# A change to a kernel

A Trainium2 kernel in Tile for eight cores. Each change is traced through the code before it is run; then its result is given, and at the end why.

## The reference

~~~python
import numpy as np
import jax
import jax.numpy as jnp
def _softmax(x, axis=-1):
    return jax.nn.softmax(x, axis=axis)
def _gelu(x):
    return jax.nn.gelu(x, approximate=True)
def _silu(x):
    return jax.nn.silu(x)
def _sigmoid(x):
    return jax.nn.sigmoid(x)
def _layernorm(x, axis=-1, eps=1e-05):
    m = jnp.mean(x, axis=axis, keepdims=True)
    v = jnp.var(x, axis=axis, keepdims=True)
    return (x - m) / jnp.sqrt(v + eps)
def _scatter_add(tgt, idx, src, axis=0):
    return tgt.at[idx].add(src)
def _segment_sum(src, seg, n):
    return jax.ops.segment_sum(src, seg, n)
kernel_name = 'mk_xattn_seq_d1_seqx_r2_40f633'
def setup_float32(seed: int=0):
    np.random.seed(seed)
    _w = jnp.asarray
    def _rec_inputs():
        import jax
        import jax.numpy as jnp
        _rk = jax.random.key(0)
        x = -0.000719 + 1.001 * jax.random.normal(jax.random.fold_in(_rk, 1), (2, 2048, 640), jnp.float32)
        _lenS = 2048 - jax.random.randint(jax.random.fold_in(_rk, 7), (2,), 0, max(1, 2048 // 4) + 1, jnp.int32)
        _lenS2 = 154 - jax.random.randint(jax.random.fold_in(_rk, 8), (2,), 0, max(1, 154 // 4) + 1, jnp.int32)
        _ctx_2048P = jax.random.normal(jax.random.fold_in(_rk, 11), (2, 16, 1024), jnp.float32)
        _ctx_2048c = jax.random.dirichlet(jax.random.fold_in(_rk, 511), 0.3 * jnp.ones((16,), jnp.float32), (2, 154))
        _ctx_2048t = jnp.einsum('bsk,bkd->bsd', _ctx_2048c, _ctx_2048P)
        _ctx_2048t = _ctx_2048t * jax.lax.rsqrt(jnp.mean(jnp.square(_ctx_2048t)) + 1e-12) * 0.953939
        ctx_2048 = 0.00257118 + 0.99863 * (_ctx_2048t + 0.3 * jax.random.normal(jax.random.fold_in(_rk, 611), (2, 154, 1024), jnp.float32))
        fside_S_0 = jax.random.uniform(jax.random.fold_in(_rk, 12), (2048,), jnp.float32, 0.0, 0.999706)
        return (x, ctx_2048, fside_S_0)
    x, ctx_2048, fside_S_0 = _rec_inputs()
    def _L0_xattn_setup():
        import jax, jax.numpy as jnp
        import numpy as np
        HEADS = 20
        NUM_TOKENS = 4
        IP_SCALE = 1.0
        SEM_SCALE = 0.5
        RESCALE = 1.0
        EPS = 1e-12
        def _l2norm(x, axis=-1):
            n = jnp.sqrt(jnp.sum(x * x, axis=axis, keepdims=True))
            return x / jnp.maximum(n, EPS)
        key = jax.random.key(0)
        ks = jax.random.split(key, 10)
        B, S, C = (2, 512, 640)
        T, E = (81, 1024)
        inp = {'hidden_states': jax.random.normal(ks[0], (B, S, C), jnp.float32), 'encoder_hidden_states': jax.random.normal(ks[1], (B, T, E), jnp.float32), 'spatial_mask': jax.random.uniform(ks[2], (S,), jnp.float32), 'W_q': jax.random.normal(ks[3], (C, C), jnp.float32) * C ** (-0.5), 'W_k': jax.random.normal(ks[4], (E, C), jnp.float32) * E ** (-0.5), 'W_v': jax.random.normal(ks[5], (E, C), jnp.float32) * E ** (-0.5), 'W_k_ip': jax.random.normal(ks[6], (E, C), jnp.float32) * E ** (-0.5), 'W_v_ip': jax.random.normal(ks[7], (E, C), jnp.float32) * E ** (-0.5), 'W_out': jax.random.normal(ks[8], (C, C), jnp.float32) * C ** (-0.5), 'b_out': jnp.zeros((C,), jnp.float32)}
        return inp
    _L0_xattn_all = _L0_xattn_setup()
    _L0_xattn_in = {k: v for k, v in _L0_xattn_all.items() if k in ('W_q', 'W_k', 'W_v', 'W_k_ip', 'W_v_ip', 'W_out', 'b_out')}
    del _L0_xattn_all
    return {'x': x, 'ctx_2048': ctx_2048, 'fside_S_0': fside_S_0, 'L0_xattn_W_q': _L0_xattn_in['W_q'], 'L0_xattn_W_k': _L0_xattn_in['W_k'], 'L0_xattn_W_v': _L0_xattn_in['W_v'], 'L0_xattn_W_k_ip': _L0_xattn_in['W_k_ip'], 'L0_xattn_W_v_ip': _L0_xattn_in['W_v_ip'], 'L0_xattn_W_out': _L0_xattn_in['W_out'], 'L0_xattn_b_out': _L0_xattn_in['b_out']}
def reference_float32(x, ctx_2048, fside_S_0, L0_xattn_W_q, L0_xattn_W_k, L0_xattn_W_v, L0_xattn_W_k_ip, L0_xattn_W_v_ip, L0_xattn_W_out, L0_xattn_b_out):
    import jax
    import jax.numpy as jnp
    def _L0_xattn_ref(hidden_states, encoder_hidden_states, spatial_mask, W_q, W_k, W_v, W_k_ip, W_v_ip, W_out, b_out):
        import jax, jax.numpy as jnp
        import numpy as np
        HEADS = 20
        NUM_TOKENS = 4
        IP_SCALE = 1.0
        SEM_SCALE = 0.5
        RESCALE = 1.0
        EPS = 1e-12
        def _l2norm(x, axis=-1):
            n = jnp.sqrt(jnp.sum(x * x, axis=axis, keepdims=True))
            return x / jnp.maximum(n, EPS)
        B, S, C = hidden_states.shape
        H = HEADS
        Dh = C // H
        attn_scale = Dh ** (-0.5)
        residual = hidden_states
        text_ehs = encoder_hidden_states[:, :-NUM_TOKENS]
        ip_ehs = encoder_hidden_states[:, -NUM_TOKENS:]
        def heads(x):
            return x.reshape(B, -1, H, Dh).transpose(0, 2, 1, 3)
        q = heads(hidden_states @ W_q)
        k_t = heads(text_ehs @ W_k)
        v_t = heads(text_ehs @ W_v)
        scores_t = jnp.einsum('bhsd,bhtd->bhst', q, k_t) * attn_scale
        probs_t = jax.nn.softmax(scores_t, axis=-1)
        text_out = jnp.einsum('bhst,bhtd->bhsd', probs_t, v_t)
        text_out = text_out.transpose(0, 2, 1, 3).reshape(B, S, C)
        k_ip = heads(ip_ehs @ W_k_ip)
        v_ip = heads(ip_ehs @ W_v_ip)
        attn_scores = jnp.einsum('bhsd,bhnd->bhsn', q, k_ip) * attn_scale
        qsem = jnp.einsum('bhst,bte->bhse', probs_t, text_ehs)
        qsem = _l2norm(qsem)
        ip_n = _l2norm(ip_ehs)
        sem = jnp.einsum('bhse,bne->bhsn', qsem, ip_n)
        sem = jax.lax.stop_gradient(sem)
        fused = attn_scores + SEM_SCALE * sem
        probs_ip = jax.nn.softmax(fused, axis=-1)
        probs_ip = probs_ip * spatial_mask[None, None, :, None]
        ip_out = jnp.einsum('bhsn,bhnd->bhsd', probs_ip, v_ip)
        ip_out = ip_out.transpose(0, 2, 1, 3).reshape(B, S, C)
        out = text_out + IP_SCALE * ip_out
        out = out @ W_out + b_out
        out = out + residual
        return out / RESCALE
    x = _L0_xattn_ref(x, ctx_2048, fside_S_0, L0_xattn_W_q, L0_xattn_W_k, L0_xattn_W_v, L0_xattn_W_k_ip, L0_xattn_W_v_ip, L0_xattn_W_out, L0_xattn_b_out)
    return x
_drawn_inputs = setup_float32
def setup_float32(seed=0):
    import zlib
    import numpy as np
    out = dict(_drawn_inputs(seed))
    spreads = {'L0_xattn_b_out': (0.0, 0.1)}
    factors = {}
    for name, (base, spread) in spreads.items():
        noise = np.random.default_rng([zlib.crc32(name.encode()), seed]).standard_normal(out[name].shape)
        drawn = base * np.exp(spread * noise) if base else spread * noise
        out[name] = jnp.asarray(drawn.astype(out[name].dtype))
    for name, factor in factors.items():
        out[name] = (out[name] * factor).astype(out[name].dtype)
    return out
def setup_inputs():
    return {k: jnp.asarray(v).astype(jnp.bfloat16) for k, v in setup_float32(0).items()}
def reference(**inputs):
    out = reference_float32(**{k: v.astype(jnp.float32) for k, v in inputs.items()})
    return jax.tree.map(lambda v: v.astype(jnp.bfloat16), out)
~~~

## The kernel

This version passes the check below. Lines that stand in the diff are not repeated here, as marked.

~~~python
from concourse import mybir
import concourse.bass as bass
from concourse.libnrt import PhysicalAddress, get_dma_mask_from_physical, logical_to_physical_core_id
F32 = mybir.dt.float32
BF = mybir.dt.bfloat16
AF = mybir.ActivationFunctionType
ALU = mybir.AluOpType
# ... lines 8 to 13 stand in the diff
def input_shard_spec():
    return {
        "x": ("core_a", QUARTER, None),
        "ctx_2048": ("core_a", None, None),
        "fside_S_0": (QUARTER,),
        "L0_xattn_W_k": (None, QUARTER),
        "L0_xattn_W_v": (None, QUARTER),
        "L0_xattn_W_k_ip": (None, QUARTER),
        "L0_xattn_W_v_ip": (None, QUARTER),
    }
def _phys(arm, rank):
    base = arm.logical - arm.logical % 8
    return logical_to_physical_core_id(base + rank, arm.node_id_4, trn_type="TRN2")
def kernel(tc, ins, outs):
    nc = tc.nc
    out = outs[0]
    x = ins["x"].rearrange("b s c -> (b s) c").rearrange("(p k) c -> p k c", k=4)
    ctx = ins["ctx_2048"].rearrange("b t e -> (b t) e")
    out_t = out.rearrange("b s c -> (b s) c").rearrange("(r p k) c -> p r k c", p=128, k=4)
    with (
        tc.sbuf_pool(name="const", bufs=1) as cp,
        tc.sbuf_pool(name="work", bufs=2) as wp,
        tc.sbuf_pool(name="emp", bufs=7) as ep,
        tc.psum_pool(name="psc", bufs=2) as psc,
        tc.psum_pool(name="pgm", bufs=2) as pgm,
# ... lines 39 to 50 stand in the diff
        xs = ct([128, 4, 640], BF, "xs")
        bias = ct([128, 640], BF, "bias")
# ... lines 53 to 77 stand in the diff
        vipt = ct([128, 480], BF, "vipt")
        gbd = ct([128, 128], BF, "gbd")
# ... lines 80 to 124 stand in the diff
        recv = [ct([128, 8, 640], BF, f"recv{i}") for i in range(4)]
        mine = [ct([128, 640], BF, f"mine{i}") for i in range(4)]
        with tc.collective(replica_groups=GROUPS, shared_outs=[kT[:], vm4[:], vl4[:], *[r[:] for r in recv]], sems=5) as cc:
            for arm in tc.SwitchCoreId([ET.Pool]):
                r = arm.logical % 8
                b, q = r // 4, r % 4
                me = _phys(arm, r)
                taken = 0
                transfers = []
                for q2 in range(4):
                    to = _phys(arm, b * 4 + q2)
                    pa = PhysicalAddress.from_phys(to, node_id=arm.node_id_4)
                    free = get_dma_mask_from_physical(me, to) & ~taken
                    es = [e for e in range(16) if free >> e & 1][:4]
                    assert len(es) == 4
                    m = sum(1 << e for e in es)
                    taken |= m
                    def D(ap):
                        return bass.Dst(ap, rid=pa.rid, pnc=pa.pnc, write_sem=cc.sems[4].sem)
                    transfers.append(bass.RemoteDMATransfer(
                        dma_engine_mask=m,
                        pieces=[([kts[:]], [D(kT[32 * q:32 * q + 32])]),
                                ([vms[:]], [D(vm4[:, q, :])]),
                                ([vls[:]], [D(vl4[32 * q:32 * q + 22, :])])],
# ... lines 149 to 329 stand in the diff
                    root = _phys(arm, 0)
                    masks = [get_dma_mask_from_physical(_phys(arm, q), root) for q in range(8)]
                    if r == 0:
                        nc.sync.dma_start(out=out_t[:, 0, i, :], in_=mine[i][:])
                        cc.wait_inc(cc.sems[i], sum(bin(m).count("1") for m in masks[1:]), acquire=[recv[i][:]])
                        nc.sync.dma_start(out=out_t[:, 1:8, i, :], in_=recv[i][:, 1:8, :])
                    else:
# ... lines 337 to 346 stand in the diff
~~~

## The check

Each version is built for the chip and then run in the instruction-level simulator with its race detector on. The run must end, and the outputs must be finite and agree with the reference within bounds. A version can fail by a data race, a semaphore race, a deadlock, NaN or inf, wrong values, a read of memory that it has not written, or a refusal by the build. The simulator fills memory that was never written with NaN and refuses most reads of bytes that still belong to an earlier tile. Tile gives a tile its slot at its first write; tiles of one tag take their slots in the order in which the code first writes them, while other ready work may be reordered; a deadlock over slots is found when the kernel is built.

## Change 1, to the kernel above

~~~diff
--- before.py
+++ after.py
@@ -8,6 +8,7 @@
 AX = mybir.AxisListType
 ET = mybir.EngineType
 EPS2 = 1e-24
+LNS = 2.0 ** 20
 SCALE = 32 ** -0.5
 GROUPS = [list(range(8))]
 QUARTER = ("core_b", "hbm")
@@ -39,12 +40,13 @@
         tc.psum_pool(name="pgl", bufs=1) as pgl,
         tc.psum_pool(name="pvz", bufs=1) as pvz,
         tc.psum_pool(name="pmi", bufs=1) as pmi,
+        tc.manual_schedule(engines={ET.PE, ET.Activation, ET.DVE, ET.Pool, ET.SP}),
     ):
         def ct(shape, dt, name):
             return cp.tile(shape, dt, name=name)
+        V, A, T, P = nc.vector, nc.scalar, nc.tensor, nc.gpsimd
         ctxm = ct([128, 1024], BF, "ctxm")
         ctxl = ct([26, 1024], BF, "ctxl")
-        ctxip = ct([4, 1024], BF, "ctxip")
         wk, wv, wki, wvi = (ct([128, 8, 160], BF, n) for n in ("wk", "wv", "wki", "wvi"))
         wq = ct([128, 5, 640], BF, "wq")
         wout = ct([128, 5, 640], BF, "wout")
@@ -53,25 +55,22 @@
         mask = ct([128, 4], BF, "mask")
         nc.sync.dma_start(out=ctxm[:], in_=ctx[0:128, :])
         nc.scalar.dma_start(out=ctxl[:], in_=ctx[128:154, :])
-        for t, n, eng in ((wk, "L0_xattn_W_k", nc.sync), (wv, "L0_xattn_W_v", nc.scalar),
-                          (wki, "L0_xattn_W_k_ip", nc.sync), (wvi, "L0_xattn_W_v_ip", nc.scalar)):
-            eng.dma_start(out=t[:], in_=ins[n].rearrange("(p k) c -> p k c", k=8))
-        nc.scalar.dma_start(out=ctxip[:], in_=ctx[150:154, :])
+        for t, n in ((wk, "L0_xattn_W_k"), (wv, "L0_xattn_W_v"), (wki, "L0_xattn_W_k_ip"), (wvi, "L0_xattn_W_v_ip")):
+            nc.sync.dma_start(out=t[:], in_=ins[n].rearrange("(p k) c -> p k c", k=8))
         nc.sync.dma_start(out=xs[:], in_=x)
-        nc.scalar.dma_start(out=wq[:], in_=ins["L0_xattn_W_q"].rearrange("(p k) c -> p k c", k=5))
+        nc.sync.dma_start(out=wq[:], in_=ins["L0_xattn_W_q"].rearrange("(p k) c -> p k c", k=5))
+        nc.sync.dma_start(out=mask[:], in_=ins["fside_S_0"].rearrange("(p k) -> p k", k=4))
         wo = ins["L0_xattn_W_out"].rearrange("(j g d) c -> j d g c", j=4, g=5)
         for j in range(4):
             nc.sync.dma_start(out=wout[32 * j:32 * j + 32], in_=wo[j])
         nc.sync.dma_start(out=bias[:], in_=ins["L0_xattn_b_out"][:].partition_broadcast(128))
-        nc.scalar.dma_start(out=mask[:], in_=ins["fside_S_0"].rearrange("(p k) -> p k", k=4))
+        warm = ct([128, 512], BF, "warm")
+        V.memset(warm[:], 0.0)
         ident = ct([128, 128], BF, "ident")
-        nc.gpsimd.memset(ident[:], 0.0)
-        nc.gpsimd.affine_select(out=ident[:], in_=ident[:], compare_op=ALU.not_equal, fill=1.0,
-                                base=0, pattern=[[-1, 128]], channel_multiplier=1)
-        mhalf = ct([128, 20], F32, "mhalf")
-        nc.gpsimd.memset(mhalf[:], -0.5)
+        P.memset(ident[:], 0.0)
+        P.affine_select(out=ident[:], in_=ident[:], compare_op=ALU.not_equal, fill=1.0,
+                        base=0, pattern=[[-1, 128]], channel_multiplier=1)
         ones = ct([128, 1], BF, "ones")
-        nc.vector.memset(ones[:], 1.0)
         kz = ct([128, 5, 4, 128], BF, "kz")
         kbd = ct([128, 5, 128], BF, "kbd")
         kip = ct([128, 5, 16], BF, "kip")
@@ -80,45 +79,73 @@
         bdv = ct([128, 5, 148], BF, "bdv")
         g2ml = ct([128, 32], BF, "g2ml")
         bdone = ct([128, 4], BF, "bdone")
-        nc.gpsimd.memset(kz[:], 0.0)
-        nc.gpsimd.memset(bdv[:], 0.0)
+        vmm = ct([128, 4, 5, 37], BF, "vmm")
+        V.memset(ones[:], 1.0)
         for t in (kbd, kip, vipt, gbd, g2ml, bdone):
-            nc.vector.memset(t[:], 0.0)
+            V.memset(t[:], 0.0)
         for j in range(4):
-            nc.vector.memset(bdone[32 * j:32 * j + 32, j:j + 1], 1.0)
-        vmm = ct([128, 4, 5, 37], BF, "vmm")
-        nc.gpsimd.memset(vmm[:, :, :, 36:37], 1.0)
+            V.memset(bdone[32 * j:32 * j + 32, j:j + 1], 1.0)
+        P.memset(bdv[:], 0.0)
+        P.memset(vmm[:, :, :, 36:37], 1.0)
+        for j in range(4):
+            P.memset(bdv[32 * j:32 * j + 22, :, 37 * j + 36:37 * j + 37], 1.0)
+        P.memset(kz[:], 0.0)
+        A.preload_act_table_set("natural_log_exp_and_others")
+        pw = psc.tile([128, 512], F32, name="sc")
+        for _ in range(8):
+            T.matmul(pw[:], lhsT=warm[:, 0:128], rhs=warm[:], start=True, stop=True)
         ctxT = ct([128, 8, 154], BF, "ctxT")
         for hf in range(2):
-            pt = psc.tile([128, 4, 154], BF, name="sc")
+            pt = pgm.tile([128, 4, 154], BF, name="gm")
             for k4 in range(4):
                 k = hf * 4 + k4
-                nc.tensor.transpose(pt[:, k4, 0:128], ctxm[:, k::8], ident[:])
-                nc.tensor.transpose(pt[:, k4, 128:154], ctxl[:, k::8], ident[0:26, 0:26])
+                T.transpose(pt[:, k4, 0:128], ctxm[:, k::8], ident[:])
+                T.transpose(pt[:, k4, 128:154], ctxl[:, k::8], ident[0:26, 0:26])
             if hf == 0:
-                nc.vector.tensor_copy(ctxT[:, 0:4, :], pt[:])
+                V.tensor_copy(ctxT[:, 0:4, :], pt[:])
             else:
-                nc.scalar.copy(ctxT[:, 4:8, :], pt[:])
+                A.copy(ctxT[:, 4:8, :], pt[:])
+        junk = ct([26, 1024], BF, "junk")
+        ssq = ct([26, 1], F32, "ssq")
+        A.activation(junk[:], ctxl[:], AF.Square, accum_out=ssq[:])
+        V.tensor_scalar(ssq[:], ssq[:], EPS2, None, ALU.max)
+        rip = ct([26, 1], F32, "rip")
+        A.activation(rip[:], ssq[:], AF.Ln, scale=LNS)
+        A.activation(rip[:], rip[:], AF.Exp, scale=-0.5)
+        rsel = ct([26, 4], BF, "rsel")
+        V.tensor_scalar(rsel[:], ident[0:26, 22:26], rip[:], LNS ** 0.5, ALU.mult, ALU.mult)
+        sel = ct([26, 4, 32], BF, "sel")
+        V.memset(sel[:], 0.0)
+        V.tensor_copy(sel[0:22, :, 0:22], ident[0:22, 0:22].unsqueeze(1).to_broadcast([22, 4, 22]))
         kts = ct([32, 5, 158], BF, "kts")
         vms = ct([128, 160], BF, "vms")
         vls = ct([22, 160], BF, "vls")
-        pk = pgm.tile([128, 158], F32, name="gm")
-        pk5 = pgm.tile([32, 158], F32, name="gm")
+        pk = pvz.tile([128, 158], F32, name="vza")
+        pk5 = pvz.tile([32, 158], F32, name="vzb")
         for dst, c0, c1 in ((pk, 0, 128), (pk5, 128, 160)):
-            for w, lo, hi, t0, t1 in ((wk, 0, 150, 0, 150), (wki, 150, 154, 150, 154), (wvi, 154, 158, 150, 154)):
+            for k in range(8):
+                T.matmul(dst[:, 0:150], lhsT=wk[:, k, c0:c1], rhs=ctxT[:, k, 0:150], start=k == 0, stop=k == 7)
+        pv = psc.tile([128, 160], F32, name="sc")
+        pvl = psc.tile([22, 160], F32, name="sc")
+        for k in range(8):
+            T.matmul(pv[:], lhsT=ctxT[:, k, 0:128], rhs=wv[:, k, :], start=k == 0, stop=k == 7)
+        A.copy(vms[:], pv[:])
+        for k in range(8):
+            T.matmul(pvl[:], lhsT=ctxT[:, k, 128:150], rhs=wv[:, k, :], start=k == 0, stop=k == 7)
+        V.tensor_copy(vls[:], pvl[:])
+        pg = pgm.tile([128, 150], F32, name="gm")
+        for k in range(8):
+            T.matmul(pg[:], lhsT=ctxT[:, k, 0:128], rhs=ctxT[:, k, 0:150], start=k == 0, stop=k == 7)
+        gmm = ct([128, 128], BF, "gmm")
+        A.copy(gmm[:], pg[:, 0:128])
+        A.mul(g2ml[:, 0:22], pg[:, 128:150], 2.0)
+        for w, lo in ((wki, 150), (wvi, 154)):
+            for dst, c0, c1 in ((pk, 0, 128), (pk5, 128, 160)):
                 for k in range(8):
-                    nc.tensor.matmul(dst[:, lo:hi], lhsT=w[:, k, c0:c1], rhs=ctxT[:, k, t0:t1], start=k == 0, stop=k == 7)
+                    T.matmul(dst[:, lo:lo + 4], lhsT=w[:, k, c0:c1], rhs=ctxT[:, k, 150:154], start=k == 0, stop=k == 7)
         for g in range(4):
-            (nc.vector.tensor_copy if g % 2 else nc.scalar.copy)(kts[:, g, :], pk[32 * g:32 * g + 32, :])
-        nc.vector.tensor_copy(kts[:, 4, :], pk5[:])
-        pv = pvz.tile([128, 160], F32, name="vza")
-        pvl = pvz.tile([22, 160], F32, name="vzb")
-        for k in range(8):
-            nc.tensor.matmul(pv[:], lhsT=ctxT[:, k, 0:128], rhs=wv[:, k, :], start=k == 0, stop=k == 7)
-        for k in range(8):
-            nc.tensor.matmul(pvl[:], lhsT=ctxT[:, k, 128:150], rhs=wv[:, k, :], start=k == 0, stop=k == 7)
-        nc.scalar.copy(vms[:], pv[:])
-        nc.vector.tensor_copy(vls[:], pvl[:])
+            (V.tensor_copy if g % 2 else A.copy)(kts[:, g, :], pk[32 * g:32 * g + 32, :])
+        V.tensor_copy(kts[:, 4, :], pk5[:])
         kT = ct([128, 5, 158], BF, "kT")
         vm4 = ct([128, 4, 160], BF, "vm4")
         vl4 = ct([128, 160], BF, "vl4")
@@ -149,181 +176,208 @@
                     ))
                 cc.remote_dma_fused(transfers)
             cc.wait_inc(cc.sems[4], 16, acquire=[kT[:], vm4[:], vl4[:]])
-            gmm = ct([128, 128], BF, "gmm")
-            pg = psc.tile([128, 150], F32, name="sc")
+            pgx = pgm.tile([26, 154], F32, name="gm")
             for k in range(8):
-                nc.tensor.matmul(pg[:], lhsT=ctxT[:, k, 0:128], rhs=ctxT[:, k, 0:150], start=k == 0, stop=k == 7)
-            nc.scalar.copy(gmm[:], pg[:, 0:128])
-            nc.scalar.mul(g2ml[:, 0:22], pg[:, 128:150], 2.0)
-            sq = ct([4, 1024], F32, "sq")
-            ssq = ct([4, 1], F32, "ssq")
-            nc.vector.tensor_tensor(sq[:], ctxip[:], ctxip[:], ALU.mult)
-            nc.vector.tensor_reduce(ssq[:], sq[:], axis=AX.X, op=ALU.add)
-            nc.vector.tensor_scalar(ssq[:], ssq[:], EPS2, None, ALU.max)
-            rip = ct([4, 1], F32, "rip")
-            nc.gpsimd.tensor_tensor(rip[:], ssq[:], mhalf[0:4, 0:1], ALU.pow)
-            pm = psc.tile([4, 150], F32, name="sc")
-            for k in range(8):
-                nc.tensor.matmul(pm[:], lhsT=ctxT[:, k, 150:154], rhs=ctxT[:, k, 0:150], start=k == 0, stop=k == 7)
-            mts = ct([4, 150], BF, "mts")
-            nc.vector.tensor_scalar(mts[:], pm[:], rip[:], None, ALU.mult)
-            pl = psc.tile([22, 26], F32, name="sc")
-            for k in range(8):
-                nc.tensor.matmul(pl[:, 0:22], lhsT=ctxT[:, k, 128:150], rhs=ctxT[:, k, 128:150], start=k == 0, stop=k == 7)
-            nc.tensor.matmul(pl[:, 22:26], lhsT=mts[:, 128:150], rhs=ident[0:4, 0:4], start=True, stop=True)
-            gls = ct([22, 26], BF, "gls")
-            nc.vector.tensor_copy(gls[:], pl[:])
-            sel = ct([22, 4, 32], BF, "sel")
-            nc.vector.tensor_copy(sel[:], ident[0:22, 0:32].unsqueeze(1).to_broadcast([22, 4, 32]))
-            pr = psc.tile([128, 26], F32, name="sc")
-            nc.tensor.matmul(pr[:], lhsT=sel[:].rearrange("p a b -> p (a b)"), rhs=gls[:], start=True, stop=True)
+                T.matmul(pgx[:], lhsT=ctxT[:, k, 128:154], rhs=ctxT[:, k, 0:154], start=k == 0, stop=k == 7)
+            gx = ct([26, 154], BF, "gx")
+            V.tensor_copy(gx[:], pgx[:])
+            xT = ct([128, 5, 512], BF, "xT")
+            def xtr(k):
+                pt = psc.tile([128, 512], BF, name="sc")
+                for st in range(4):
+                    T.transpose(pt[:, st * 128:(st + 1) * 128], xs[:, st, k::5], ident[:])
+                (V.tensor_copy if k % 2 == 0 else A.copy)(xT[:, k, :], pt[:])
+            xtr(0)
+            xtr(1)
+            pmm = pmi.tile([128, 4], F32, name="mi")
+            T.matmul(pmm[:], lhsT=gx[:, 0:128], rhs=rsel[:], start=True, stop=True)
+            V.tensor_copy(vmm[:].rearrange("p a b c -> p (a b) c")[:, :, 32:36], pmm[:].unsqueeze(1).to_broadcast([128, 20, 4]))
+            xtr(2)
+            pl = pmi.tile([22, 4], F32, name="mi")
+            T.matmul(pl[:], lhsT=gx[:, 128:150], rhs=rsel[:], start=True, stop=True)
+            gls = ct([26, 26], BF, "gls")
+            V.memset(gls[:], 0.0)
+            V.tensor_copy(gls[0:22, 0:22], gx[0:22, 128:150])
+            V.tensor_copy(gls[0:22, 22:26], pl[:])
+            xtr(3)
+            xtr(4)
+            pr = pmi.tile([128, 26], F32, name="mi")
+            T.matmul(pr[:], lhsT=sel[:].rearrange("p a b -> p (a b)"), rhs=gls[:], start=True, stop=True)
             for j in range(4):
-                P = slice(32 * j, 32 * j + 32)
-                nc.vector.tensor_copy(gbd[P, 32 * j:32 * j + 22], pr[P, 0:22])
-                nc.vector.tensor_copy(bdv[P, :, 37 * j + 32:37 * j + 36], pr[P, 22:26].unsqueeze(1).to_broadcast([32, 5, 4]))
-                nc.gpsimd.memset(bdv[32 * j:32 * j + 22, :, 37 * j + 36:37 * j + 37], 1.0)
-            pmm = psc.tile([128, 4], F32, name="sc")
-            nc.tensor.matmul(pmm[:], lhsT=mts[:, 0:128], rhs=ident[0:4, 0:4], start=True, stop=True)
-            nc.vector.tensor_copy(vmm[:].rearrange("p a b c -> p (a b) c")[:, :, 32:36], pmm[:].unsqueeze(1).to_broadcast([128, 20, 4]))
+                R = slice(32 * j, 32 * j + 32)
+                V.tensor_copy(gbd[R, 32 * j:32 * j + 22], pr[R, 0:22])
+                V.tensor_copy(bdv[R, :, 37 * j + 32:37 * j + 36], pr[R, 22:26].unsqueeze(1).to_broadcast([32, 5, 4]))
             wqp = ct([128, 5, 5, 128], BF, "wqp")
             for k in range(5):
-                (nc.vector if k % 2 == 0 else nc.gpsimd).tensor_copy(
+                (P if k in (1, 3) else V).tensor_copy(
                     wqp[:, k].rearrange("p g (j d) -> p g j d", d=32),
                     wq[:, k, :].rearrange("p (j g d) -> p g j d", j=4, g=5))
-            xT = ct([128, 5, 512], BF, "xT")
-            for k in range(5):
-                pt = pgm.tile([128, 512], BF, name="gm")
-                for st in range(4):
-                    nc.tensor.transpose(pt[:, st * 128:(st + 1) * 128], xs[:, st, k::5], ident[:])
-                (nc.vector.tensor_copy if k % 2 else nc.scalar.copy)(xT[:, k, :], pt[:])
             qT = ct([128, 5, 512], BF, "qT")
-            for g in range(5):
+            def qproj(g):
                 pq = pgm.tile([128, 512], F32, name="gm")
-                for k in range(5):
-                    nc.tensor.matmul(pq[:], lhsT=wqp[:, k, g, :], rhs=xT[:, k, :], start=k == 0, stop=k == 4)
-                (nc.vector.tensor_copy if g % 2 else nc.scalar.copy)(qT[:, g, :], pq[:])
+                for k in (0, 2, 4, 1, 3):
+                    T.matmul(pq[:], lhsT=wqp[:, k, g, :], rhs=xT[:, k, :], start=k == 0, stop=k == 3)
+                A.copy(qT[:, g, :], pq[:])
+            qproj(0)
+            maskf = ct([128, 4], F32, "maskf")
+            V.tensor_copy(maskf[:], mask[:])
+            P.tensor_copy(vmm[:].rearrange("p a b c -> p (a b) c")[:, :, 0:32],
+                          vm4[:].rearrange("p q c -> p (q c)").rearrange("p (h d) -> p h d", d=32))
+            for j in range(4):
+                R = slice(32 * j, 32 * j + 32)
+                RL = slice(32 * j, 32 * j + 22)
+                V.tensor_copy(kbd[R, :, 32 * j:32 * j + 22], kT[R, :, 128:150])
+                V.tensor_copy(kz[R, :, j, :], kT[R, :, 0:128])
+                P.tensor_copy(bdv[RL, :, 37 * j:37 * j + 32], vl4[RL, :].rearrange("p (g d) -> p g d", d=32))
+            for j in range(4):
+                R = slice(32 * j, 32 * j + 32)
+                V.tensor_copy(kip[R, :, 4 * j:4 * j + 4], kT[R, :, 150:154])
+                V.tensor_copy(vipt[R].rearrange("p (g c) -> p g c", c=96)[:, :, 4 * j:4 * j + 4], kT[R, :, 154:158])
+            for g in range(1, 5):
+                qproj(g)
             xb = ct([128, 4, 640], F32, "xb")
             for st in range(4):
-                nc.gpsimd.tensor_tensor(xb[:, st, :], xs[:, st, :], bias[:], ALU.add)
-            maskf = ct([128, 4], F32, "maskf")
-            nc.gpsimd.tensor_copy(maskf[:], mask[:])
-            for j in range(4):
-                P = slice(32 * j, 32 * j + 32)
-                PL = slice(32 * j, 32 * j + 22)
-                (nc.vector.tensor_copy if j % 2 else nc.scalar.copy)(kz[P, :, j, :], kT[P, :, 0:128])
-                nc.vector.tensor_copy(kbd[P, :, 32 * j:32 * j + 22], kT[P, :, 128:150])
-                nc.vector.tensor_copy(kip[P, :, 4 * j:4 * j + 4], kT[P, :, 150:154])
-                nc.gpsimd.tensor_copy(vipt[P].rearrange("p (g c) -> p g c", c=96)[:, :, 4 * j:4 * j + 4], kT[P, :, 154:158])
-                nc.gpsimd.tensor_copy(bdv[PL, :, 37 * j:37 * j + 32], vl4[PL, :].rearrange("p (g d) -> p g d", d=32))
-            nc.gpsimd.tensor_copy(vmm[:].rearrange("p a b c -> p (a b) c")[:, :, 0:32],
-                                  vm4[:].rearrange("p q c -> p (q c)").rearrange("p (h d) -> p h d", d=32))
+                P.tensor_tensor(xb[:, st, :], xs[:, st, :], bias[:], ALU.add)
             us = ct([80, 640], BF, "us")
-            for hf in range(2):
+            def build_us(hf):
                 C = slice(320 * hf, 320 * hf + 320)
                 pu = pmi.tile([80, 320], F32, name="mi")
                 for g in range(5):
-                    nc.tensor.matmul(pu[:], lhsT=vipt[:, 80 * g:80 * g + 80], rhs=wout[:, g, C], start=g == 0, stop=g == 4)
-                nc.scalar.copy(us[:, C], pu[:])
-            state = {}
-            def main(i):
-                S = slice(128 * i, 128 * i + 128)
-                eL = wp.tile([128, 5, 128], BF, name="eL")
+                    T.matmul(pu[:], lhsT=vipt[:, 80 * g:80 * g + 80], rhs=wout[:, g, C], start=g == 0, stop=g == 4)
+                V.tensor_copy(us[:, C], pu[:])
+            st_ = [dict() for _ in range(4)]
+            rows = lambda i: slice(128 * i, 128 * i + 128)
+            flat = lambda t: t.rearrange("p a b -> p (a b)")
+            def sc_left(i):
+                S = st_[i]
+                S["eL"] = eL = wp.tile([128, 5, 128], BF, name="eL")
                 sc = psc.tile([128, 512], F32, name="sc")
                 for g in range(4):
-                    nc.tensor.matmul(sc[:, 128 * g:128 * g + 128], lhsT=kbd[:, g, :], rhs=qT[:, g, S], start=True, stop=True)
-                nc.scalar.activation(eL[:, 0:4, :].rearrange("p g s -> p (g s)"), sc[:], AF.Exp, scale=SCALE)
+                    T.matmul(sc[:, 128 * g:128 * g + 128], lhsT=kbd[:, g, :], rhs=qT[:, g, rows(i)], start=True, stop=True)
+                A.activation(flat(eL[:, 0:4, :]), sc[:], AF.Exp, scale=SCALE)
                 sc = psc.tile([128, 512], F32, name="sc")
-                nc.tensor.matmul(sc[:, 0:128], lhsT=kbd[:, 4, :], rhs=qT[:, 4, S], start=True, stop=True)
-                nc.scalar.activation(eL[:, 4, :], sc[:, 0:128], AF.Exp, scale=SCALE)
-                vza = pvz.tile([128, 504], F32, name="vza")
-                vzb = pvz.tile([128, 464], F32, name="vzb")
-                gl = pgl.tile([128, 4, 128], F32, name="gl")
-                gl4 = vzb[:, 336:464]
-                nc.tensor.matmul(gl[:].rearrange("p g s -> p (g s)"), lhsT=gbd[:], rhs=eL[:, 0:4, :].rearrange("p g s -> p (g s)"), start=True, stop=False, skip_group_check=True)
-                nc.tensor.matmul(gl4, lhsT=gbd[:], rhs=eL[:, 4, :], start=True, stop=False, skip_group_check=True)
-                prods = []
+                T.matmul(sc[:, 0:128], lhsT=kbd[:, 4, :], rhs=qT[:, 4, rows(i)], start=True, stop=True)
+                A.activation(eL[:, 4, :], sc[:, 0:128], AF.Exp, scale=SCALE)
+            def sc_main(i, g):
+                sc = psc.tile([128, 512], F32, name="sc")
+                for j in range(4):
+                    T.matmul(sc[:, 128 * j:128 * j + 128], lhsT=kz[:, g, j, :], rhs=qT[:, g, rows(i)], start=True, stop=True)
+                st_[i]["em", g] = em = ep.tile([128, 4, 128], BF, name="em")
+                A.activation(flat(em[:]), sc[:], AF.Exp, scale=SCALE)
+            def vz_of(i, g):
+                S = st_[i]
+                return (S["vza"], g) if g < 3 else (S["vzb"], g - 3)
+            def g_main(i, g):
+                S = st_[i]
+                if g == 0:
+                    S["vza"] = pvz.tile([128, 492], F32, name="vza")
+                if g == 3:
+                    S["vzb"] = pvz.tile([128, 476], F32, name="vzb")
+                em = S["em", g]
+                gm = pgm.tile([128, 512], F32, name="gm")
+                T.matmul(gm[:], lhsT=gmm[:], rhs=flat(em[:]), start=True, stop=True)
+                S["pd", g] = pd = ep.tile([128, 4, 128], BF, name="pd")
+                V.tensor_tensor(flat(pd[:]), gm[:], flat(em[:]), ALU.mult)
+                vz, gg = vz_of(i, g)
+                ao = 444 if g < 3 else 296
+                v = vz[:, 148 * gg:148 * gg + 148]
+                T.matmul(v, lhsT=S["eL"][:, g, :], rhs=bdv[:, g, :], start=gg == 0, stop=False, skip_group_check=True)
+                for j in range(4):
+                    T.matmul(v[:, 37 * j:37 * j + 37], lhsT=em[:, j, :], rhs=vmm[:, j, g, :], start=False, stop=True, skip_group_check=True)
+                T.matmul(vz[:, ao + 16 * gg:ao + 16 * gg + 16], lhsT=qT[:, g, rows(i)], rhs=kip[:, g, :], start=False, stop=True, skip_group_check=True)
+            def g_left(i, g):
+                S = st_[i]
+                if g == 0:
+                    S["gl"] = pgl.tile([128, 4, 128], F32, name="gl")
+                tgt = S["gl"][:, g, :] if g < 4 else S["vzb"][:, 348:476]
+                for j in range(4):
+                    T.matmul(tgt[32 * j:32 * j + 32, :], lhsT=g2ml[:], rhs=S["em", g][:, j, :], start=g == 0, stop=False, skip_group_check=True)
+            def g_finish(i):
+                S = st_[i]
+                eL = S["eL"]
+                T.matmul(S["vzb"][:, 348:476], lhsT=gbd[:], rhs=eL[:, 4, :], start=False, stop=True, skip_group_check=True)
+                T.matmul(flat(S["gl"][:]), lhsT=gbd[:], rhs=flat(eL[:, 0:4, :]), start=False, stop=True, skip_group_check=True)
+                S["pL"] = pL = wp.tile([128, 5, 128], BF, name="pL")
+                V.tensor_tensor(pL[:, 4, :], S["vzb"][:, 348:476], eL[:, 4, :], ALU.mult)
+                V.tensor_tensor(pL[:, 0:4, :], S["gl"][:], eL[:, 0:4, :], ALU.mult)
+            def s_main(i, g):
+                s4 = st_[i]["vzb"][:, 328 + 4 * g:332 + 4 * g]
+                pd = st_[i]["pd", g]
+                for j in range(4):
+                    T.matmul(s4[:, j:j + 1], lhsT=pd[:, j, :], rhs=ones[:], start=False, stop=False, skip_group_check=True)
+            def s_left(i):
                 for g in range(5):
-                    vz, gg = (vza, g) if g < 3 else (vzb, g - 3)
-                    so, ao = (444, 456) if g < 3 else (296, 304)
-                    sc = psc.tile([128, 512], F32, name="sc")
-                    for j in range(4):
-                        nc.tensor.matmul(sc[:, 128 * j:128 * j + 128], lhsT=kz[:, g, j, :], rhs=qT[:, g, S], start=True, stop=True)
-                    em = ep.tile([128, 4, 128], BF, name="em")
-                    emf = em[:].rearrange("p j s -> p (j s)")
-                    nc.scalar.activation(emf, sc[:], AF.Exp, scale=SCALE)
-                    gm = pgm.tile([128, 512], F32, name="gm")
-                    nc.tensor.matmul(gm[:], lhsT=gmm[:], rhs=emf, start=True, stop=True)
-                    pd = ep.tile([128, 4, 128], BF, name="pd")
-                    nc.vector.tensor_tensor(pd[:].rearrange("p j s -> p (j s)"), gm[:], emf, ALU.mult)
-                    tgt = gl[:, g, :] if g < 4 else gl4
-                    for j in range(4):
-                        nc.tensor.matmul(tgt[32 * j:32 * j + 32, :], lhsT=g2ml[:], rhs=em[:, j, :], start=False, stop=True, skip_group_check=True)
-                    v = vz[:, 148 * gg:148 * gg + 148]
-                    nc.tensor.matmul(v, lhsT=eL[:, g, :], rhs=bdv[:, g, :], start=True, stop=False, skip_group_check=True)
-                    for j in range(4):
-                        nc.tensor.matmul(v[:, 37 * j:37 * j + 37], lhsT=em[:, j, :], rhs=vmm[:, j, g, :], start=False, stop=True, skip_group_check=True)
-                    nc.tensor.matmul(vz[:, ao + 16 * gg:ao + 16 * gg + 16], lhsT=qT[:, g, S], rhs=kip[:, g, :], start=True, stop=True)
-                    prods.append(pd)
-                pL = wp.tile([128, 5, 128], BF, name="pL")
-                nc.vector.tensor_tensor(pL[:, 0:4, :], gl[:], eL[:, 0:4, :], ALU.mult)
-                nc.vector.tensor_tensor(pL[:, 4, :], gl4, eL[:, 4, :], ALU.mult)
+                    s4 = st_[i]["vzb"][:, 328 + 4 * g:332 + 4 * g]
+                    T.matmul(s4, lhsT=st_[i]["pL"][:, g, :], rhs=bdone[:], start=False, stop=True, skip_group_check=True)
+            def norm(i, part):
+                S = st_[i]
+                if part == 0:
+                    S["zr"] = wp.tile([128, 20], F32, name="zr")
+                    S["sn"] = wp.tile([128, 20, 4], F32, name="sn")
+                    S["at"] = wp.tile([128, 20, 32], BF, name="at")
+                    S["asb"] = wp.tile([128, 12, 4], F32, name="asb")
+                vz, h0, nh = ((S["vza"], 0, 12), (S["vzb"], 12, 8))[part]
+                H = slice(h0, h0 + nh)
+                t = vz[:, 0:37 * nh].rearrange("p (h c) -> p h c", c=37)
+                zr = S["zr"]
+                V.reciprocal(zr[:, H], t[:, :, 36])
+                V.tensor_tensor(S["sn"][:, H, :], t[:, :, 32:36], zr[:, H].unsqueeze(2).to_broadcast([128, nh, 4]), ALU.mult)
+                if part == 0:
+                    A.copy(S["asb"][:], vz[:, 444:492].rearrange("p (h n) -> p h n", n=4))
+                V.tensor_tensor(S["at"][:, H, :], t[:, :, 0:32], zr[:, H].unsqueeze(2).to_broadcast([128, nh, 32]), ALU.mult)
+            def tail1(i):
+                S = st_[i]
+                n2 = wp.tile([128, 20], F32, name="n2")
+                zr = S["zr"]
+                V.tensor_tensor(n2[:], S["vzb"][:, 328:348], zr[:], ALU.mult)
+                V.tensor_tensor(n2[:], n2[:], zr[:], ALU.mult)
+                V.tensor_scalar(n2[:], n2[:], EPS2, None, ALU.max)
+                S["rn"] = rn = wp.tile([128, 20], F32, name="rn")
+                A.activation(n2[:], n2[:], AF.Ln, scale=LNS)
+                A.activation(rn[:], n2[:], AF.Exp, scale=-0.5)
+            def tail2(i):
+                S = st_[i]
+                S["f"] = f = wp.tile([128, 20, 4], F32, name="f")
+                K = 2.0 * SCALE * LNS ** -0.5
+                V.tensor_tensor(f[:], S["sn"][:], S["rn"][:].unsqueeze(2).to_broadcast([128, 20, 4]), ALU.mult)
+                V.scalar_tensor_tensor(f[:, 12:20, :], S["vzb"][:, 296:328].rearrange("p (h n) -> p h n", n=4), K, f[:, 12:20, :], ALU.mult, ALU.add)
+                V.scalar_tensor_tensor(f[:, 0:12, :], S["asb"][:], K, f[:, 0:12, :], ALU.mult, ALU.add)
+                mx = wp.tile([128, 20], F32, name="mx")
+                V.tensor_reduce(mx[:], f[:], axis=AX.X, op=ALU.max)
+                V.tensor_tensor(f[:], f[:], mx[:].unsqueeze(2).to_broadcast([128, 20, 4]), ALU.subtract)
+                S["pe"] = pe = wp.tile([128, 20, 4], F32, name="pe")
+                A.activation(pe[:], f[:], AF.Exp, scale=0.5 * LNS ** 0.5)
+            def tail3(i):
+                S = st_[i]
+                sm = wp.tile([128, 20], F32, name="sm")
+                V.tensor_reduce(sm[:], S["pe"][:], axis=AX.X, op=ALU.add)
+                V.reciprocal(sm[:], sm[:])
+                S["pip"] = pip = wp.tile([128, 20, 4], BF, name="pip")
+                V.scalar_tensor_tensor(pip[:], S["pe"][:], maskf[:, i:i + 1], sm[:].unsqueeze(2).to_broadcast([128, 20, 4]), ALU.mult, ALU.mult)
+            def tr(i):
+                S = st_[i]
+                pt = pmi.tile([128, 6, 128], BF, name="mi")
+                atf = flat(S["at"][:])
                 for g in range(5):
-                    vz, gg = (vza, g) if g < 3 else (vzb, g - 3)
-                    so = 444 if g < 3 else 296
-                    s4 = vz[:, so + 4 * gg:so + 4 * gg + 4]
-                    nc.tensor.matmul(s4, lhsT=pL[:, g, :], rhs=bdone[:], start=True, stop=False, skip_group_check=True)
-                    for j in range(4):
-                        nc.tensor.matmul(s4[:, j:j + 1], lhsT=prods[g][:, j, :], rhs=ones[:], start=False, stop=True, skip_group_check=True)
-                state[i] = (vza, vzb)
-            def tail(i):
-                vza, vzb = state.pop(i)
-                zr = wp.tile([128, 20], F32, name="zr")
-                n2 = wp.tile([128, 20], F32, name="n2")
-                sn = wp.tile([128, 20, 4], F32, name="sn")
-                at = wp.tile([128, 20, 32], BF, name="at")
-                for vz, h0, nh, so in ((vza, 0, 12, 444), (vzb, 12, 8, 296)):
-                    H = slice(h0, h0 + nh)
-                    t = vz[:, 0:37 * nh].rearrange("p (h c) -> p h c", c=37)
-                    nc.vector.reciprocal(zr[:, H], t[:, :, 36])
-                    nc.vector.tensor_tensor(at[:, H, :], t[:, :, 0:32], zr[:, H].unsqueeze(2).to_broadcast([128, nh, 32]), ALU.mult)
-                    nc.vector.tensor_tensor(sn[:, H, :], t[:, :, 32:36], zr[:, H].unsqueeze(2).to_broadcast([128, nh, 4]), ALU.mult)
-                    nc.vector.tensor_tensor(n2[:, H], vz[:, so:so + nh], zr[:, H], ALU.mult)
-                nc.gpsimd.tensor_tensor(n2[:], n2[:], zr[:], ALU.mult)
-                nc.gpsimd.tensor_scalar(n2[:], n2[:], EPS2, None, ALU.max)
-                rn = wp.tile([128, 20], F32, name="rn")
-                nc.gpsimd.tensor_tensor(rn[:], n2[:], mhalf[:], ALU.pow)
-                nc.gpsimd.tensor_tensor(sn[:], sn[:], rn[:].unsqueeze(2).to_broadcast([128, 20, 4]), ALU.mult)
-                f = wp.tile([128, 20, 4], F32, name="f")
-                for vz, h0, nh, ao in ((vza, 0, 12, 456), (vzb, 12, 8, 304)):
-                    H = slice(h0, h0 + nh)
-                    nc.vector.scalar_tensor_tensor(f[:, H, :], vz[:, ao:ao + 4 * nh].rearrange("p (h n) -> p h n", n=4), 2.0 * SCALE, sn[:, H, :], ALU.mult, ALU.add)
-                mx = wp.tile([128, 20], F32, name="mx")
-                nc.vector.tensor_reduce(mx[:], f[:], axis=AX.X, op=ALU.max)
-                nc.gpsimd.tensor_tensor(f[:], f[:], mx[:].unsqueeze(2).to_broadcast([128, 20, 4]), ALU.subtract)
-                pe = wp.tile([128, 20, 4], F32, name="pe")
-                nc.scalar.activation(pe[:], f[:], AF.Exp, scale=0.5)
-                sm = wp.tile([128, 20], F32, name="sm")
-                nc.vector.tensor_reduce(sm[:], pe[:], axis=AX.X, op=ALU.add)
-                nc.vector.reciprocal(sm[:], sm[:])
-                nc.gpsimd.tensor_scalar(sm[:], sm[:], maskf[:, i:i + 1], None, ALU.mult)
-                pip = wp.tile([128, 20, 4], BF, name="pip")
-                nc.gpsimd.tensor_tensor(pip[:], pe[:], sm[:].unsqueeze(2).to_broadcast([128, 20, 4]), ALU.mult)
-                pt = pmi.tile([128, 6, 128], BF, name="mi")
-                atf = at[:].rearrange("p h d -> p (h d)")
+                    T.transpose(pt[:, g, :], atf[:, 128 * g:128 * g + 128], ident[:])
+                T.transpose(pt[0:80, 5, :], flat(S["pip"][:]), ident[:])
+                S["aT"] = aT = wp.tile([128, 5, 128], BF, name="aT")
+                S["pT"] = pT = wp.tile([80, 128], BF, name="pT")
+                A.copy(aT[:], pt[:, 0:5, :])
+                A.copy(pT[:], pt[0:80, 5, :])
+            def outproj(i, hf):
+                S = st_[i]
+                C = slice(320 * hf, 320 * hf + 320)
+                po = pmi.tile([128, 320], F32, name="mi")
                 for g in range(5):
-                    nc.tensor.transpose(pt[:, g, :], atf[:, 128 * g:128 * g + 128], ident[:])
-                nc.tensor.transpose(pt[0:80, 5, :], pip[:].rearrange("p h n -> p (h n)"), ident[:])
-                aT = wp.tile([128, 5, 128], BF, name="aT")
-                pT = wp.tile([80, 128], BF, name="pT")
-                nc.scalar.copy(aT[:], pt[:, 0:5, :])
-                nc.scalar.copy(pT[:], pt[0:80, 5, :])
-                for hf in range(2):
-                    C = slice(320 * hf, 320 * hf + 320)
-                    po = pmi.tile([128, 320], F32, name="mi")
-                    for g in range(5):
-                        nc.tensor.matmul(po[:], lhsT=aT[:, g, :], rhs=wout[:, g, C], start=g == 0, stop=False)
-                    nc.tensor.matmul(po[:], lhsT=pT[:], rhs=us[:, C], start=False, stop=True)
-                    nc.vector.tensor_tensor(mine[i][:, C], po[:], xb[:, i, C], ALU.add)
+                    T.matmul(po[:], lhsT=S["aT"][:, g, :], rhs=wout[:, g, C], start=g == 0, stop=False)
+                T.matmul(po[:], lhsT=S["pT"][:], rhs=us[:, C], start=False, stop=True)
+                if i == 3:
+                    V.tensor_tensor(mine[i][:, C], po[:], xb[:, i, C], ALU.add)
+                else:
+                    tmp = wp.tile([128, 320], F32, name="tmp")
+                    A.copy(tmp[:], po[:])
+                    P.tensor_tensor(mine[i][:, C], tmp[:], xb[:, i, C], ALU.add)
             def send(i):
                 for arm in tc.SwitchCoreId([ET.Pool, ET.SP]):
                     r = arm.logical % 8
@@ -337,10 +391,54 @@
                         pa = PhysicalAddress.from_phys(root, node_id=arm.node_id_4)
                         cc.remote_dma(recv[i][:, r, :], mine[i][:], remote_sem=cc.sems[i], pid=pa.pnc,
                                       routing_id=pa.rid, dma_engine_mask=masks[r])
-            main(0)
-            for i in range(1, 4):
-                main(i)
-                tail(i - 1)
-                send(i - 1)
-            tail(3)
+            sc_left(0)
+            sc_main(0, 0)
+            for i in range(4):
+                p = i - 1
+                for g in range(5):
+                    if g < 4:
+                        sc_main(i, g + 1)
+                    elif i < 3:
+                        sc_left(i + 1)
+                        sc_main(i + 1, 0)
+                    g_main(i, g)
+                    if g == 0 and i:
+                        s_main(p, 4)
+                        s_left(p)
+                        norm(p, 1)
+                        tail1(p)
+                    g_left(i, g)
+                    if g >= 1 and g - 1 != 3:
+                        pass
+                    if i:
+                        if g == 1:
+                            tail2(p)
+                        elif g == 2:
+                            tail3(p)
+                            tr(p)
+                        elif g == 3:
+                            outproj(p, 0)
+                        elif g == 4:
+                            outproj(p, 1)
+                    elif g in (1, 2):
+                        build_us(g - 1)
+                    if g == 3:
+                        s_main(i, 0)
+                        s_main(i, 1)
+                        s_main(i, 2)
+                        norm(i, 0)
+                g_finish(i)
+                s_main(i, 3)
+                if i == 3:
+                    s_main(3, 4)
+                    s_left(3)
+                    norm(3, 1)
+                    tail1(3)
+                    tail2(3)
+                    tail3(3)
+                    tr(3)
+                    outproj(3, 0)
+                    outproj(3, 1)
+                if i:
+                    send(p)
             send(3)
~~~

### Trace

1. Hunks in order.
   - Hunk 1: adds `LNS = 2.0 ** 20`.
   - Hunk 2: adds `tc.manual_schedule(...)` over five engines and the aliases V, A, T, P; drops `ctxip`.
   - Hunk 3: moves most loads to the sync queue; drops `mhalf`; adds `warm`.
   - Hunk 4: reorders memsets; adds warm-up matmuls in `sc`; puts the ctx transposes in `gm`; computes the inverse norm with Square, Ln and Exp; adds `rsel`, a wider `sel`, `pk`/`pk5` in `vza`/`vzb`, and `pv`/`pvl` in `sc`.
   - Hunk 5: adds `gx`, `pmm`, `pl`, `pr` in `mi`; splits the main loop into pieces with one PSUM start per bank in `vza` and `vzb`; moves all 20 norm columns into `vzb`.
   - Hunk 6: the interleaved driver loop.

2. Does issue in code order deadlock over slots? A single-buffer tag stops only if a new tile is first written before the previous tile's last access in the code.
   - `vza`: written at `g_main(i,0)`. The previous tile is last read by `norm(p,0)` at g == 3 of trip p, including `A.copy(S["asb"][:], vz[:, 444:492]...)`. `tail2` reads `asb`, not `vza`.
   - `vzb`: written at `g_main(i,3)`. The previous tile is last read in `tail2(p)` at g == 1.
   - `gl`: written at `g_left(i,0)`, last read in `g_finish(p)`.
   - `pk`/`pk5`: last read by the `kts` copies, before `g_main(0,0)`.
   - `mi`: `pmm`, `pl`, `pr`, two `pu`, then `pt`, `po`, `po` per trip, each evacuated before the next.
   
   No cycle is seen in these tags.

3. Two-buffer and seven-buffer tags.
   - `sc`: `pw`, `pv`, `pvl`, five transposes, then score tiles. Each read follows its writes, and `pv` is copied before `pvl` starts.
   - `gm`: each tile is read immediately after its writes.
   - `pd` has 7 slots. In trip 1 at g = 0, `pd(0,4)` is still unread when `pd(1,0)` is written; `pd(0,0..3)` have been read. The peak is five live, from the four of g = 0..3 plus a margin.
   - `eL(i+1)` is written at g == 4 of trip i while `eL(i)` lives: two of two. `eL(i-1)` ended in `g_finish(i-1)`.
   - `at(i)` is written at g == 3, after `tr(p)` at g == 2.

4. Do the written bits support the single starts? In `vza`, g = 0 has `start=gg == 0` over 128 partitions, clearing the bank's bits on all four quadrants. Columns 0:148 are written, and the `vmm` matmuls add onto them. Columns 444:460 have clear bits, so `start=False` overwrites. At g = 1, columns 148:296 and 460:476 are likewise clear. The end is 444 + 48 = 492, or 1968 bytes. The Trainium skill's PSUM page gives exactly this idiom: first flag only on the first matmul in the bank and quadrant, later groups on disjoint columns.

5. `vzb`: start at g = 3. The regions are 0:296, 296:328, 328:348 and 348:476, which are disjoint and total 1904 bytes. `s_main(i,0..2)` comes after `g_main(i,3)`, so its single columns overwrite; `s_left` later adds all four columns of each g. `s_main(i,3)` follows `g_finish`, and `s_main(p,4)` runs at g == 0 of the next trip, both before `tail1` reads 328:348. `g_left(i,4)` uses `start=False` into 348:476, where bits are clear, and `g_finish` adds `gbd`. No second start occurs in the bank.

6. `gl`: at g = 0, four matmuls with `start=True` go to partitions 32j:32j+32. Each clears only its own quadrant. For g = 1, 2, 3 the columns are clear and are overwritten; `g_finish` then adds over 512 columns. This agrees with the old sum in another order.

7. `pk` has starts in 0:150, then 150:154, then 154:158. A later start clears bits but not data, and no earlier group is still open. All 158 columns are written before the `kts` copies.

8. Inverse norm algebra. Row 150 + n is `ctxl` row 22 + n. `rip` is (LNS·ssq)^-0.5, and `rsel` multiplies by LNS^0.5 and the identity columns 22:26. `gx` holds ctx[128+t]·ctx[s], so `gx[:, 0:128].T @ rsel` is the normalised dot product, [128, 4]. `gls` is zeroed over 26 rows before rows 0:22 are filled. `sel` is zero in columns 22:32 and rows 22:26. Thus `pr` has 26 rows of contraction, all written, and zeros in rows 22..31 of each block.

9. Tail algebra. `rn` is n2^-0.5 / 1024. `K = 2.0 * SCALE * LNS ** -0.5` scales scores by the same 1/1024, and the exponent's `0.5 * LNS ** 0.5` is 512. The result is SCALE·a + 0.5·sem, as in the reference. The floor 1e-24 times 2^20 stays positive, so Ln is finite. `tail3` gives pe·mask·(1/sum).

10. First writers. `ident` columns 22:26 come from Pool before `rsel`. `bdv` ones follow its zero memset on Pool, and later copies cover columns 37j:37j+36. `vmm` column 36 is set on Pool, 32:36 by `pmm`, 0:32 from `vm4`. `maskf` and `xb` are written before use. `us` is built in trip 0 at g = 1 and 2, before `outproj(0,0)`. `mine` is filled in both halves before each `send`. The old slice name `P` is now `R`, so the Pool alias survives.

11. Operand rules. Every `P.` operation uses SBUF; `po` goes through `tmp` first. `pd`, `pL`, `norm` and `tail2` each have one PSUM tensor and one SBUF tensor. `gm` and `sc` score outputs are 512 fp32, one bank. The PSUM tags total 2 + 2 + 1 + 2 + 1 = 8 banks. Accumulating outputs such as `ssq` are F32.

12. ACT copies `asb` from `vza` next to VectorE reads of that bank. The Trainium skill says even read against read collides in one bank and quadrant. Both operate on one tile, and Tile serialises same-bank accesses of two engines within a tensor, so this is ordered. The changes leave operations traced through Tile rather than bare semaphores.

13. Collective. `cc.wait_inc(cc.sems[4], 16, ...)` meets four senders of four engines each. Its sources `kts`, `vms`, `vls` precede the arm in code. In `send`, rank 0 waits for the others, and no rank after the gather waits on rank 0. An in-order stall on rank 0 cannot close a cycle. The middle of the fused-transfer arm is left out and unjudged.

14. Correction to step 3: `pd` at trip i, g = 3 is written before `s_main(i,0..2)`, so four are live. After them, with `pd(i,4)`, only two remain. Seven slots are ample.

15. Weighing: no fault follows from the printed lines. The riskiest new access is the `start=False` writing into 328:476 of `vzb`; `start=gg == 0` in `g_main(i,3)` closes it by clearing the whole bank first. What remains open is the builder's treatment of `manual_schedule` and `preload_act_table_set`. The forecast is a pass.

Verdict before the run: it passes the check (chance of passing: 82 in 100).

### Result

The version passed the check.

## Why change 1 passed

A near version gave wrong values:

~~~text
AssertionError: relative error 4.492521e-02 > 2e-2
assert 0.044925209292725504 < 0.02
~~~

From that version to this one:

~~~diff
--- before.py
+++ after.py
@@ -282,8 +282,8 @@
                 ao = 444 if g < 3 else 296
                 v = vz[:, 148 * gg:148 * gg + 148]
-                T.matmul(v, lhsT=S["eL"][:, g, :], rhs=bdv[:, g, :], start=True, stop=False, skip_group_check=True)
+                T.matmul(v, lhsT=S["eL"][:, g, :], rhs=bdv[:, g, :], start=gg == 0, stop=False, skip_group_check=True)
                 for j in range(4):
                     T.matmul(v[:, 37 * j:37 * j + 37], lhsT=em[:, j, :], rhs=vmm[:, j, g, :], start=False, stop=True, skip_group_check=True)
-                T.matmul(vz[:, ao + 16 * gg:ao + 16 * gg + 16], lhsT=qT[:, g, rows(i)], rhs=kip[:, g, :], start=True, stop=True)
+                T.matmul(vz[:, ao + 16 * gg:ao + 16 * gg + 16], lhsT=qT[:, g, rows(i)], rhs=kip[:, g, :], start=False, stop=True, skip_group_check=True)
             def g_left(i, g):
                 S = st_[i]
@@ -292,5 +292,5 @@
                 tgt = S["gl"][:, g, :] if g < 4 else S["vzb"][:, 348:476]
                 for j in range(4):
-                    T.matmul(tgt[32 * j:32 * j + 32, :], lhsT=g2ml[:], rhs=S["em", g][:, j, :], start=True, stop=False, skip_group_check=True)
+                    T.matmul(tgt[32 * j:32 * j + 32, :], lhsT=g2ml[:], rhs=S["em", g][:, j, :], start=g == 0, stop=False, skip_group_check=True)
             def g_finish(i):
                 S = st_[i]
@@ -305,5 +305,5 @@
                 pd = st_[i]["pd", g]
                 for j in range(4):
-                    T.matmul(s4[:, j:j + 1], lhsT=pd[:, j, :], rhs=ones[:], start=True, stop=False, skip_group_check=True)
+                    T.matmul(s4[:, j:j + 1], lhsT=pd[:, j, :], rhs=ones[:], start=False, stop=False, skip_group_check=True)
             def s_left(i):
                 for g in range(5):
~~~

The riskiest place is the set of sums left open in shared PSUM banks. The deciding rule is the Trainium skill's: on trn2 a start matmul clears the written bits of the whole 2 KiB bank in the quadrants it writes, leaving the data, and a later `start=False` matmul overwrites where the bit is clear.

In the passing version each quadrant of a `vza`, `vzb` or `gl` tile of the main loop has one opening. In `vzb`, `start=gg == 0` at g = 3 clears the bits, so the 20 columns of `s_main` overwrite once and keep their bits for `s_left`. In `gl`, `start=g == 0` opens each quadrant once, and g = 1 to 3 write clear columns.

In the near version every `g_left` started. After g = 3 only the last 128 of `gl`'s 512 columns had bits, so `g_finish` overwrote the `g2ml` term in the other 384. Each `s_main` column also started, and at g = 4 the `v` and `kip` starts hit `vzb` again. Only the last column, g = 4 and j = 3, kept its bit, so `s_left` overwrote 19 of 20. Both losses spoil the squared norm that scales the semantic score: finite values and `0.0449 > 2e-2`. Which loss weighed more is not run separately.

The trace in hindsight. The forecast was right. Steps 4 to 6 decided it, and step 15 names the right line.

Step 1 says hunk 5 adds `pmm`, `pl` and `pr`: they were there already, in `sc`, and move to `mi`; `gx` is a new SBUF tile.

Step 3: "The peak is five live" is false: four, as step 14 corrects. Step 3 also says "`pv` is copied before `pvl` starts": that is code order only. `pw`, `pv`, `pvl` alternate over two slots, so `pvl` need not wait for that copy.

Step 11: "each have one PSUM tensor and one SBUF tensor" is false for `tail2`: its first product, its `asb` line, its max and its subtract read SBUF only. In `norm`, the `reciprocal` and the `asb` copy read one PSUM tensor alone.

Step 13: "rank 0 waits" is loose: `cc.wait_inc` holds no engine by default; the later access to `recv[i]` waits.

The result settles step 15's doubt about `manual_schedule` and `preload_act_table_set`, in the simulator. Step 13 also says the middle of the fused-transfer arm is left out: false, since the printed kernel runs to `([vls[:]], ...)` and the diff goes on from the closing `))` and `cc.remote_dma_fused(transfers)`.

To carry over. When a change interleaves several open accumulations in one PSUM bank, list every start in that bank and quadrant in issue order, and check that none falls between a sum's first write and its last add.
